# A change to a kernel

A Trainium2 kernel in raw Bass. Each change is traced through the code before it is run; then its result is given, and at the end why.

## The inputs

From the reference program:

~~~python
kernel_name = 'mk_flamingo_gated_d1_seqx_r8_b3ad37'
~~~

The reference program's inputs, by name, type and shape:

~~~text
x: float32 [4, 256, 256]
ctx_1024: float32 [4, 256, 128]
g_xattn: float32 [1]
g_ffn: float32 [1]
L0_xattn_in_proj_w: float32 [256, 128]
L0_xattn_conv_w: float32 [256, 4]
L0_xattn_conv_b: float32 [256]
L0_xattn_x_proj_w: float32 [40, 256]
L0_xattn_dt_proj_w: float32 [256, 8]
L0_xattn_dt_proj_b: float32 [256]
L0_xattn_A_log: float32 [256, 16]
L0_xattn_D: float32 [256]
L0_ffn_gate_w: float32 [8, 256]
L0_ffn_shared_wg: float32 [352, 256]
L0_ffn_shared_wu: float32 [352, 256]
L0_ffn_shared_wd: float32 [256, 352]
L0_ffn_exp_wg: float32 [8, 176, 256]
L0_ffn_exp_wu: float32 [8, 176, 256]
L0_ffn_exp_wd: float32 [8, 256, 176]
~~~

## The kernel

This version passes the check below. Parts that the changes do not touch are left out, as marked.

~~~python
from contextlib import ExitStack
import numpy as np
import concourse.bass as bass
from concourse import mybir
F32 = mybir.dt.float32
BF16 = mybir.dt.bfloat16
F32R = mybir.dt.float32r
U32 = mybir.dt.uint32
ALU = mybir.AluOpType
ACT = mybir.ActivationFunctionType
P = 128
B, L, D = 4, 256, 256
DM, DI, DS, DC, DR = 128, 256, 16, 4, 8
EH = DI // P
LH = L // P
KT = D // P
NE, FF = 8, 176
NU = NE + 2
FCAT = NU * FF
FB = (FCAT + P - 1) // P
LASTF = FCAT - (FB - 1) * P
SCALE = 2.5
EPS = 1e-5
PC_CONVW = 0
PC_CONVB = PC_CONVW + EH * DC
PC_DTB = PC_CONVB + EH
PC_D = PC_DTB + EH
PC_ALOG = PC_D + EH
PC_GX = PC_ALOG + EH * DS
PC_GF = PC_GX + 1
NPC = PC_GF + 1
XROWS = 3 * 2 * DS
XM = XROWS + DR
WARM = (6, 20, 1, 6)
PE_STATES = 8
DA_RING, DBU_RING, PROD_RING, HT_RING = 2, 3, 3, 4
STEPS = B * DS
NS = LH
HALF = DS // NS
W = NS * EH * P
TILES = B * LH
UNITS = B * LH * NU
NSPLIT = NU // 2
GROUPS = [(0, 4), (4, 8), (8, 12), (12, FB)]
NG = len(GROUPS)
def group_last_unit(g):
    return (min(GROUPS[g][1] * P, FCAT) - 1) // FF
def part_end(p):
    return (p + 1) * HALF
def step_range(m):
    b, n = divmod(m, DS)
    half, k = divmod(n, HALF)
    return b, NS * k, half * P, (half + 1) * P
AT = {"spread_c": 0.669, "keep_ends": 0.9, "scan": 0.39, "prod": 1.713}
BEFORE = {"project": 3.496, "project_out": 4.382, "tap0": 4.519, "tap1": 5.199, "tap2": 7.081, "tanh_u": 7.435,
          "silu_u": 7.735, "xproj": 7.802, "xproj_out": 8.529, "split0": 8.98, "split1": 9.2, "split2": 9.4, "dt": 9.6, "dt_out": 10.243, "soft_exp": 10.6,
          "log_1": 11.02, "soft_log": 11.2, "log_2": 11.6, "delta0": 12.485, "delta1": 13.151, "delta2": 13.574}
SHIFT = (0, 0.019, -0.078, -0.07)
BEHIND = {"skip": -0.408, "y_sum": 1.5, "gate_y": 1.726, "to_tokens": 2.226, "residual": 2.843, "stats": 3.129, "variance": 3.347,
          "norm": 3.7, "to_features": 4.27, "to_features_out": 4.937, "features_hi": 4.947, "features_lo": 4.989,
          "logits": 4.994, "logits_out": 5.188, "route": 5.4}
CHAIN_FROM = 1.3
CHAIN = (1.003, 1.144, 0.937, 1.145, 0.93, 1.152, 1.157, 1.225)
GATE = {"z_stats": 1.097, "z_norm": 4.198, "z_gate": 5.1}
WEIGHTS_FROM, WEIGHTS_EVERY = 4, 1.5
UNIT = {"up": 0, "gate": 0.026, "mul": 0.302, "hidden": 0.321}
SHARED_FROM, ROUTED_FROM = 5, -0.3
UNITS_PER_STEP = (1.149, 1.248, 1.248, 1.252, 1.248, 1.234, 1.199, 0.916)
def unit_times():
    at = []
    for unit in range(UNITS):
        t, j = divmod(unit, NU)
        time = part_end(t) + CHAIN_FROM + (SHARED_FROM - CHAIN_FROM if j < 2 else ROUTED_FROM - CHAIN_FROM) * CHAIN[t]
        if at:
            time = max(time, at[-1] + 1 / UNITS_PER_STEP[t])
        at.append(time)
    return at
def groups_after(unit, lag):
    u0 = unit - lag
    if u0 < 0 or u0 >= UNITS:
        return []
    t, j = divmod(u0, NU)
    return [NG * t + g for g in range(NG) if group_last_unit(g) == j]
DOWN_TIME = 1.9
HOLDS = {"project": ("M", "tap2"), "xproj": ("M", "split2"), "dt": ("M", "log_2"), "y_sum": ("D", "gate_y"),
         "to_tokens": ("D", "residual"), "to_features": ("D", "to_features_out"), "logits": ("D", "route"),
         "down": ("D", "finish")}
def one_at_a_time(times):
    order, held = [], {"M": None, "D": ("gate_y", 0)}
    streams = ({task: "before" for task in BEFORE} | {task: "behind" for task in BEHIND}
               | {task: "units" for task in UNIT} | {"down": "down", "finish": "down"})
    waiting = {stream: [] for stream in ("before", "behind", "units", "down")}
    def holds(task, i):
        if task == "up":
            return ("M", "hidden") if groups_after(i, 2) else None
        return None if (task, i) == ("y_sum", 0) else HOLDS.get(task)
    def place(task, i):
        order.append((task, i))
        for bank in held:
            if held[bank] == (task, i):
                held[bank] = None
        if holds(task, i):
            bank, until = holds(task, i)
            held[bank] = (until, i)
    def may(task, i):
        return not holds(task, i) or held[holds(task, i)[0]] is None
    for time, task, i in times:
        if task in streams:
            waiting[streams[task]].append((task, i))
        else:
            place(task, i)
        moved = True
        while moved:
            moved = False
            for queue in waiting.values():
                while queue and may(*queue[0]):
                    place(*queue.pop(0))
                    moved = True
    assert not any(waiting.values())
    return order
def schedule():
    times = [(m + AT[task], task, m) for m in range(STEPS) for task in ("spread_c", "scan", "prod")]
    times += [(m + AT["keep_ends"], "keep_ends", m) for m in range(STEPS) if m % DS < HALF]
    times += [(DS * (b - 1) + at + SHIFT[b], task, b) for b in range(1, B) for task, at in BEFORE.items()]
    times += [(DS * b + at, task, b) for b in range(B) for task, at in GATE.items()]
    times += [(part_end(p) + CHAIN_FROM + (at - CHAIN_FROM) * CHAIN[p], task, p) for p in range(TILES)
              for task, at in BEHIND.items()]
    times += [(WEIGHTS_FROM + WEIGHTS_EVERY * k + late, task, k) for k in range(NSPLIT)
              for late, task in ((0.0, "weights_hi"), (0.6, "weights_lo"))]
    at = unit_times()
    for unit in range(UNITS):
        times += [(at[unit] + UNIT[task], task, unit) for task in ("up", "hidden")]
        after = at[min(unit + 1, UNITS - 1)] + (unit + 1 == UNITS)
        times += [(after + UNIT[task], task, unit) for task in ("gate", "mul")]
    for t in range(TILES - 1):
        ready = at[min(NU * t + NU + 2, UNITS - 1)]
        times += [(ready - 0.001, "down", t), (ready + DOWN_TIME, "finish", t)]
    prologue = [(task, 0) for task in (
        "load", "project", "project_out", "tap0", "tap1", "tap2", "tanh_u", "silu_u", "xproj", "xproj_out", "split0",
        "dt", "split1", "split2", "dt_out", "soft_exp", "log_1", "soft_log", "log_2")]
    prologue += [("spread_b", 0), ("spread_b", 1)]
    prologue += [(task, 0) for task in ("delta0", "delta1", "delta2", "first")]
    return prologue + one_at_a_time(sorted(times)) + [("flush", UNITS), ("finish", TILES - 1)]
def mixer(nc, ctxT, x, params, w_in, w_x, w_dt, w_gate, w_up, w_down, ident_in, sel_in, out):
    order = schedule()
    with ExitStack() as stack:
        def sb(name, shape, dt=F32):
            return stack.enter_context(nc.sbuf_tensor(name, shape, dt))
        def ps(name, shape, dt=F32):
            return stack.enter_context(nc.psum_tensor(name, shape, dt))
        def sem(name):
            return stack.enter_context(nc.semaphore(name))
# ... lines 153 to 157 left out
        wdt = sb("wdt", [P, DI])
        wg = sb("wg", [P, KT, NE])
        wup = sb("wup", [P, NU - NSPLIT, KT, 2 * FF])
        whi = sb("whi", [P, NSPLIT, KT, 2 * FF], F32R)
        wlo = sb("wlo", [P, NSPLIT, KT, 2 * FF], F32R)
        wdn = sb("wdn", [P, FB, D])
        ident = sb("ident", [P, P])
        sel = sb("sel", [P, 2 * DS, P], BF16)
        zeros = sb("zeros", [P, 512], BF16)
        cwh = sb("cwh", [P, EH * DC + EH])
        aneg = sb("aneg", [P, EH * DS])
        aexp = sb("aexp", [P, EH * DS])
        gtanh = sb("gtanh", [P, 2])
        gates = sb("gates", [P, 2])
        minus_half = sb("minus_half", [P, B * LH])
        zst = sb("zst", [P, B * LH, 6])
        zmv = sb("zmv", [P, B * LH, 2])
        zve = sb("zve", [P, B * LH])
        zrs = sb("zrs", [P, B * LH])
        zn = sb("zn", [P, LH, L])
        zt = sb("zt", [P, LH, L])
        sz = sb("sz", [P, LH, L])
        xh = sb("xh", [P, EH, L])
        u = sb("u", [P, 2, EH, L])
        xdbl = sb("xdbl", [P, L])
        parts = sb("parts", [XROWS, 2, L], BF16)
        dln = sb("dln", [P, EH, L])
        drel = sb("drel", [P, EH, L])
        dy = sb("dy", [P, EH, L])
        dnc = sb("dnc", [P, EH, L])
        dsum, tu = dnc, drel
        delta = sb("delta", [P, 2, EH, L])
        du = sb("du", [P, 2, EH, L])
        uD = sb("uD", [P, EH, P])
        bb = sb("bb", [P, 2, DS, L])
        dbu = sb("dbu", [P, DBU_RING, W])
        hs = sb("hs", [P, 2, W])
        prod = sb("prod", [P, PROD_RING, W])
        acc = sb("acc", [P, 2, W])
        ends = sb("ends", [P, HALF, NS * EH])
        yg = sb("yg", [P, EH, L])
        x2 = x_sb
        st2 = sb("st2", [P, LH, 6])
        mv2 = sb("mv2", [P, LH, 2])
        ve2 = sb("ve2", [P, LH])
        rs2 = sb("rs2", [P, LH])
        hn = sb("hn", [P, LH, D])
        hnT = sb("hnT", [P, 2, KT, L])
        hnhi = sb("hnhi", [P, 2, KT, P], F32R)
        hnlo = sb("hnlo", [P, 2, KT, P], F32R)
        score = sb("score", [P, 2 * NE])
        rest = sb("rest", [P, 2 * NE])
        top = sb("top", [P, 8])
        den = sb("den", [P, 1])
        rden = sb("rden", [P, 1])
        znb = sb("znb", [P, B * LH])
        znh = sb("znh", [P, B * LH])
        nb2 = sb("nb2", [P, LH])
        wtok = sb("wtok", [P, 2, LH, NE])
        tg = sb("tg", [P, 2, FF])
        ag = sb("ag", [P, 2, FF])
# ... lines 219 to 221 left out
        brows = nc.dram_tensor("brows", (B, DS, L), F32).ap()
        psA = ps("psA", [P, DA_RING, W])
        psC = ps("psC", [P, 2, 512])
        psM = ps("psM", [P, 512])
        psU = ps("psU", [P, 2, 512])
        psD = ps("psD", [P, D])
# ... lines 228 to 238 left out
        s_zst, s_zmv, s_zve, s_zrs, s_zn, s_zt, s_sz = (sem("s_zst"), sem("s_zmv"), sem("s_zve"), sem("s_zrs"),
                                                       sem("s_zn"), sem("s_zt"), sem("s_sz"))
        s_xin, s_xh, s_tap, s_tu, s_u = sem("s_xin"), sem("s_xh"), sem("s_tap"), sem("s_tu"), sem("s_u")
        s_xdbl, s_xd, s_hi, s_rest, s_parts = sem("s_xdbl"), sem("s_xd"), sem("s_hi"), sem("s_rest"), sem("s_parts")
        s_dy = sem("s_dy")
        s_dtp, s_abs, s_dnc, s_del = sem("s_dtp"), sem("s_abs"), sem("s_dnc"), sem("s_del")
        s_delta, s_du, s_uD = sem("s_delta"), sem("s_du"), sem("s_uD")
        s_relu, s_exp, s_ln = sem("s_relu"), sem("s_exp"), sem("s_ln")
# ... lines 247 to 257 left out
        staged = hcat.rearrange("p t c -> p (t c)").rearrange("p (u k f) -> p u k f", u=NSPLIT, k=KT)
        Wh = cwh[:, 0:EH * DC].rearrange("p (h k) -> p h k", h=EH)
        def tile(ap):
            return ap.rearrange("p (s h l) -> p s h l", s=NS, h=EH)
        def soft(b):
            return psM[:, :] if b else psC[:, 1, :]
        def on_pe(m):
            return m < part_end(0)
        def added(m):
            if on_pe(m):
                return s_nsum, m + 1
            part, k = divmod(m - HALF, HALF)
            return s_add, (HALF - 1) * part + max(k, 1)
        def ends_of(m):
            return HALF * (m // DS) + m % HALF + 1
        def finish_delta(engine, task, i):
            if task == "delta0":
                engine.wait_ge(s_dnc, i + 1)
                engine.wait_ge(s_relu, i + 1)
                engine.tensor_tensor(dsum[:, :, :], drel[:, :, :], dnc[:, :, :], ALU.subtract).then_inc(s_del, 1)
            elif task == "delta1":
                engine.wait_ge(s_del, i + 1)
                engine.wait_ge(s_ln, i + 1)
                if i >= 2:
                    engine.wait_ge(s_dA, DS * (i - 1))
                    engine.wait_ge(s_dbu, DS * (i - 1))
                engine.tensor_tensor(delta[:, i % 2], dln[:, :, :], dsum[:, :, :], ALU.add).then_inc(s_delta, 1)
            else:
                engine.wait_ge(s_delta, i + 1)
                engine.wait_ge(s_u, i + 1)
                engine.tensor_tensor(du[:, i % 2], delta[:, i % 2], u[:, i % 2], ALU.mult).then_inc(s_du, 1)
        block = stack.enter_context(nc.Block())
        @block.sync
        def _(sp):
# ... lines 292 to 298 left out
            for b in range(1, B):
                sp.dma_start(x_sb[:, b], x[b].rearrange("(h p) d -> p h d", p=P)).then_inc(d_x, 16)
            for task, i in order:
                if task == "xproj":
                    sp.wait_ge(s_xd, i + 1)
                    sp.dma_start(brows[i], xdbl[0:DS, :]).then_inc(d_brow, 16)
                elif task == "dt":
                    sp.wait_ge(d_brow, 16 * (i + 1))
                    if i == 0:
# ... lines 308 to 329 left out
        def _(pe):
            psM_read, psD_read = [], []
            def take_misc(reader, value):
                if psM_read:
                    pe.wait_ge(*psM_read.pop())
                psM_read.append((reader, value))
            def take_sum(reader, value):
                if psD_read:
                    pe.wait_ge(*psD_read.pop())
                psD_read.append((reader, value))
            def down(g):
                t, q = divmod(g, NG)
                if g == 0:
                    pe.wait_ge(d_wdn, 32)
                if q == 0:
                    take_sum(s_fin, t + 1)
                pe.wait_ge(s_ht, g + 1)
                for f in range(*GROUPS[q]):
                    m = P if f < FB - 1 else LASTF
                    c = (f - GROUPS[q][0]) * P
                    last = pe.matmul(psD[:, :], hT[0:m, g % HT_RING, c:c + P], wdn[0:m, f, :],
                                     start=(f == 0), stop=(f == FB - 1))
                last.then_inc(s_dn, 1)
            def spread_b(k):
                pe.wait_ge(s_parts, 1)
                for i in range(4):
                    last = pe.matmul(psU[:, k, i * P:(i + 1) * P], sel[0:XROWS, 4 * k + i, :], parts[:, 0, 0:P],
                                     start=True, stop=True)
                last.then_inc(s_bps, 1)
            def keep_warm(n):
                for _ in range(n):
                    pe.matmul(psC[:, 0, :], zeros[:, 0:P], zeros[:, :], start=True, stop=True)
            pe.wait_ge(s_blank, 1)
            keep_warm(WARM[0])
            for task, i in order:
                if i == 0 and task in ("xproj", "dt", "spread_b"):
                    keep_warm(WARM[("project", "xproj", "dt", "spread_b").index(task)])
                if task == "project":
                    take_misc(s_tap, EH * (DC - 1) * (i + 1))
                    if i == 0:
                        pe.wait_ge(d_ctx0, 16)
                        pe.wait_ge(d_win, 16)
                    if i == 1:
                        pe.wait_ge(d_ctx, 16)
                    for h in range(EH):
                        last = pe.matmul(psM[:, h * L:(h + 1) * L], win[:, h * P:(h + 1) * P], ctx_sb[:, i, :],
                                         start=True, stop=True)
                    last.then_inc(s_xin, 1)
                elif task == "xproj":
                    take_misc(s_parts, i + 1)
                    if i == 0:
                        pe.wait_ge(d_wx, 16)
                    pe.wait_ge(s_u, i + 1)
                    for h in range(EH):
                        last = pe.matmul(psM[0:XM, 0:L], wx[:, h, :], u[:, i % 2, h, :], start=(h == 0), stop=(h == EH - 1))
                    last.then_inc(s_xdbl, 1)
                elif task == "dt":
                    if i == 0:
                        pe.wait_ge(d_wdt, 16)
                    else:
                        take_misc(s_dnc, i + 1)
                    pe.wait_ge(s_xd, i + 1)
                    for h in range(EH):
                        last = pe.matmul(soft(i)[:, h * L:(h + 1) * L], wdt[XROWS:XM, h * P:(h + 1) * P],
                                         xdbl[XROWS:XM, :], start=True, stop=True)
                    last.then_inc(s_dtp, 1)
                elif task == "spread_b":
                    if i == 0:
                        pe.wait_ge(d_sel, 16)
                    spread_b(i)
                elif task == "spread_c":
# ... lines 401 to 412 left out
                    last.then_inc(s_cps, 1)
                elif task == "prod" and on_pe(i):
                    if i == 0:
                        pe.wait_ge(d_id, 16)
                        take_sum(s_yg, 1)
                    pe.wait_ge(s_prod, i + 1)
                    for j in range(LH):
                        last = pe.matmul(psD[:, :], ident[:, :], prod[:, i % PROD_RING, j * EH * P:(j + 1) * EH * P],
                                         start=(i == 0 and j == 0), stop=False)
                    last.then_inc(s_nsum, 1)
                elif task == "y_sum":
                    half = i % LH
                    if i == 0:
                        pe.wait_ge(s_uD, 1)
                        pe.matmul(psD[:, :], ident[:, :], uD[:, :, :].rearrange("p h l -> p (h l)"),
                                  start=False, stop=True).then_inc(s_ys, 1)
                    else:
                        take_sum(s_yg, i + 1)
                        pe.wait_ge(s_uD, i + 1)
                        pe.matmul(psD[:, :], ident[:, :], uD[:, :, :].rearrange("p h l -> p (h l)"),
                                  start=True, stop=False)
                        pe.wait_ge(*added(part_end(i) - 1))
                        for j in range(NS):
                            last = pe.matmul(psD[:, :], ident[:, :], acc[:, i % 2, j * EH * P:(j + 1) * EH * P],
                                             start=False, stop=(j == NS - 1))
                        last.then_inc(s_ys, 1)
                elif task == "to_tokens":
# ... lines 440 to 464 left out
                if task in ("up", "flush"):
                    for unit in ([i] if task == "up" else range(UNITS, UNITS + 4)):
                        for g in groups_after(unit, 2):
                            t, q = divmod(g, NG)
                            take_misc(s_ht, g + 1)
                            pe.wait_ge(s_mul, unit - 1)
                            for f in range(*GROUPS[q]):
                                m = P if f < FB - 1 else LASTF
                                c = (f - GROUPS[q][0]) * P
                                last = pe.transpose(psM[0:m, c:c + P], hcat[:, t % 2, f * P:f * P + m], ident[:, :])
                            last.then_inc(s_tr, 1)
                        if unit < UNITS:
                            t, j = divmod(unit, NU)
                            b, lh = divmod(t, LH)
                            if unit == 0:
# ... lines 480 to 491 left out
                            else:
# ... lines 493 to 496 left out
                                for k in range(KT):
                                    h_hi, h_lo = hnhi[:, t % 2, k, :], hnlo[:, t % 2, k, :]
                                    w_hi, w_lo = whi[:, j // 2, k, :], wlo[:, j // 2, k, :]
                                    pe.matmul(dst, h_hi, w_hi, start=(k == 0), stop=False)
                                    pe.matmul(dst, h_hi, w_lo, start=False, stop=False)
                                    last = pe.matmul(dst, h_lo, w_hi, start=False, stop=(k == KT - 1))
                            last.then_inc(s_up, 1)
                        for g in groups_after(unit, 3):
                            if g // NG == TILES - 1:
                                down(g)
                elif task == "down":
                    for g in range(NG * i, NG * (i + 1)):
                        down(g)
        @block.scalar
        def _(act):
            act.dma_start(win[:, :], w_in).then_inc(d_win, 16)
            act.dma_start(par[:, :], params).then_inc(d_par, 16)
            def exps(m):
# ... lines 515 to 523 left out
                dst = tile(psA[:, m % DA_RING])
                if m % DS in (0, 1) and m >= DS:
                    act.copy(dst[:, :, :, 0], tile(zeros[:, 0:NS * EH])[:, :, :, 0])
                c = 1 if l0 == 0 else 0
                for j in range(NS):
                    for h in range(EH):
                        last = act.activation(dst[:, j, h, c:], delta[:, b % 2, h, l0 + c:l1], ACT.Exp,
                                              scale=aneg[:, h * DS + s0 + j:h * DS + s0 + j + 1])
                last.then_inc(s_dA, 1)
            def copy_b(k):
                act.wait_ge(s_bps, k + 1)
                act.copy(bb[:, 0, 4 * k:4 * k + 4, 0:P], psU[:, k].rearrange("p (s l) -> p s l", l=P)).then_inc(s_bb, 1)
            for task, i in order:
                if task == "load":
                    act.preload_act_table_set("exp_and_others")
                    act.wait_ge(d_par, 16)
                    act.activation(gtanh[:, :], par[:, PC_GX:PC_GX + 2], ACT.Tanh).then_inc(s_gt, 1)
                    act.activation(aexp[:, :], par[:, PC_ALOG:PC_ALOG + EH * DS], ACT.Exp).then_inc(s_aexp, 1)
                elif task == "project_out":
                    act.wait_ge(s_xin, i + 1)
                    if i == 0:
                        act.wait_ge(s_half, 1)
                    else:
                        act.wait_ge(s_u, i)
                    for h in range(EH):
                        act.activation(xh[:, h, :], psM[:, h * L:(h + 1) * L], ACT.Identity,
                                       scale=Wh[:, h, DC - 1:DC],
                                       bias=cwh[:, EH * DC + h:EH * DC + h + 1]).then_inc(s_xh, 1)
                elif task == "tanh_u":
                    act.wait_ge(s_tap, EH * (DC - 1) * (i + 1))
                    if i >= 1:
                        act.wait_ge(s_del, i)
                    act.activation(tu[:, :, :], xh[:, :, :], ACT.Tanh).then_inc(s_tu, 1)
                    if i == 0:
                        act.preload_act_table_set("natural_log_exp_and_others")
                elif task == "xproj_out":
                    act.wait_ge(s_xdbl, i + 1)
                    if i >= 1:
                        act.wait_ge(s_dtp, i)
                        act.wait_ge(d_brow, 16 * i)
                    act.copy(xdbl[0:XM, :], psM[0:XM, 0:L]).then_inc(s_xd, 1)
                    if i >= 2:
                        act.wait_ge(s_cps, DS * (i - 1))
                    if i == 2:
                        act.wait_ge(s_bps, PE_STATES // 4)
                    act.wait_ge(s_xd, i + 1)
                    act.copy(parts[:, i % 2, :], xdbl[0:XROWS, :]).then_inc(s_hi, 1)
                elif task == "dt_out":
                    act.wait_ge(s_dtp, i + 1)
                    act.wait_ge(s_u, i + 1)
                    for h in range(EH):
                        last = act.activation(drel[:, h, :], soft(i)[:, h * L:(h + 1) * L], ACT.Relu,
                                              bias=par[:, PC_DTB + h:PC_DTB + h + 1])
                    last.then_inc(s_relu, 1)
                    act.wait_ge(s_relu, i + 1)
                    for h in range(EH):
                        last = act.activation(soft(i)[:, h * L:(h + 1) * L], soft(i)[:, h * L:(h + 1) * L], ACT.Abs,
                                              bias=par[:, PC_DTB + h:PC_DTB + h + 1])
                    last.then_inc(s_abs, 1)
                elif task == "soft_exp":
                    if i >= 1:
                        act.preload_act_table_set("natural_log_exp_and_others")
                    act.wait_ge(s_abs, i + 1)
                    act.activation(soft(i), soft(i), ACT.Exp, scale=-1.0).then_inc(s_exp, 1)
                elif task == "soft_log":
                    act.wait_ge(s_dy, i + 1)
                    if i >= 1:
                        act.wait_ge(s_delta, i)
                    act.activation(dln[:, :, :].rearrange("p h l -> p (h l)"), soft(i), ACT.Ln, bias=1.0).then_inc(s_ln, 1)
                elif task == "skip":
                    b, half = divmod(i, LH)
                    act.wait_ge(s_u, b + 1)
                    if i >= 1:
                        act.wait_ge(s_ys, i)
                    for h in range(EH):
                        last = act.activation(uD[:, h, :], u[:, b % 2, h, half * P:(half + 1) * P], ACT.Copy,
                                              scale=par[:, PC_D + h:PC_D + h + 1])
                    last.then_inc(s_uD, 1)
                elif task == "spread_b":
                    copy_b(i)
# ... lines 604 to 622 left out
                elif task == "z_gate":
                    act.wait_ge(s_zn, LH * (i + 1))
                    act.activation(zt[:, :, :], zn[:, :, :], ACT.Tanh, scale=0.5).then_inc(s_zt, 1)
                elif task == "norm":
                    b, h = divmod(i, LH)
# ... lines 628 to 633 left out
                elif task == "to_features_out":
                    b, h = divmod(i, LH)
                    act.wait_ge(s_hT2, i + 1)
                    if b >= 2:
                        act.wait_ge(s_up, LH * NU * (b - 1))
                    c = slice(h * P, (h + 1) * P)
                    act.copy(hnT[:, b % 2, :, c], psB).then_inc(s_hnT, 1)
                elif task == "features_hi":
                    b, h = divmod(i, LH)
                    act.wait_ge(s_hnT, i + 1)
                    if i >= 2:
                        act.wait_ge(s_up, NU * (i - 1))
                    act.copy(hnhi[:, i % 2], hnT[:, b % 2, :, h * P:(h + 1) * P]).then_inc(s_hnhi, 1)
                elif task == "weights_hi":
# ... lines 648 to 653 left out
                elif task == "gate":
                    act.wait_ge(s_up, i + 1)
                    if i >= 2:
                        act.wait_ge(s_ag, i - 1)
                    act.activation(tg[:, i % 2, :], psU[:, i % 2, 0:FF], ACT.Tanh, scale=0.5).then_inc(s_tanh, 1)
                if task in ("hidden", "flush"):
                    for unit in ([i] if task == "hidden" else range(UNITS, UNITS + 4)):
                        for g in groups_after(unit, 2):
                            q = g % NG
# ... lines 663 to 665 left out
                            full = sum(1 for f in range(*GROUPS[q]) if f < FB - 1) * P
                            last = act.copy(hT[:, g % HT_RING, 0:full], psM[:, 0:full])
                            if q == NG - 1:
                                last = act.copy(hT[0:LASTF, g % HT_RING, full:full + P], psM[0:LASTF, full:full + P])
                            last.then_inc(s_ht, 1)
        @block.vector
        def _(dve):
            links = [0]
            def link(ins):
                links[0] += 1
                ins.then_inc(s_chain, 1)
                dve.wait_ge(s_chain, links[0])
            def mul(unit):
                t, j = divmod(unit, NU)
                b, lh = divmod(t, LH)
                if unit == 0:
                    dve.wait_ge(s_wlo, NSPLIT)
                if j == 0 and t >= 2:
                    dve.wait_ge(s_tr, NG * (t - 1))
                dve.wait_ge(s_ag, unit + 1)
# ... lines 686 to 695 left out
            def after_last():
                dve.wait_ge(s_chain, links[0])
            def chained(ins):
                links[0] += 1
                ins.then_inc(s_chain, 1)
            for task, i in order:
                if task == "load":
                    dve.memset(zeros[:, :], 0.0).then_inc(s_blank, 1)
                    dve.memset(psA.rearrange("p r (c l) -> p r c l", l=P)[:, :, :, 0:1], 0.0).then_inc(s_zero, 1)
                    dve.memset(minus_half[:, :], -0.5).then_inc(s_mh, 1)
                    chained(dve.memset(score[:, NE:2 * NE], -1.0))
                    dve.wait_ge(d_par, 16)
                    dve.tensor_scalar(cwh[:, :], par[:, PC_CONVW:PC_DTB], 0.5, None, ALU.mult).then_inc(s_half, 1)
                    dve.wait_ge(s_gt, 1)
                    dve.tensor_scalar(gates[:, :], gtanh[:, :], 0.5, None, ALU.mult).then_inc(s_gates, 1)
                    dve.wait_ge(s_aexp, 1)
                    dve.tensor_scalar(aneg[:, :], aexp[:, :], -1.0, None, ALU.mult).then_inc(s_aneg, 1)
                elif task in ("tap0", "tap1", "tap2"):
                    k = int(task[-1])
                    back = DC - 1 - k
                    dve.wait_ge(s_xh, EH * (i + 1))
                    if i == 0:
                        dve.wait_ge(s_half, 1)
                    for h in range(EH):
                        if k >= 1:
                            dve.wait_ge(s_tap, EH * ((DC - 1) * i + k - 1) + h + 1)
                        dve.scalar_tensor_tensor(xh[:, h, back:L], psM[:, h * L:(h + 1) * L - back],
                                                 Wh[:, h, k:k + 1], xh[:, h, back:L],
                                                 ALU.mult, ALU.add).then_inc(s_tap, 1)
                elif task == "silu_u":
                    dve.wait_ge(s_tu, i + 1)
                    if i >= 2:
                        dve.wait_ge(s_uD, LH * (i - 1))
                        dve.wait_ge(s_du, i - 1)
                    dve.scalar_tensor_tensor(u[:, i % 2], tu[:, :, :], 1.0, xh[:, :, :], ALU.add,
                                             ALU.mult).then_inc(s_u, 1)
                elif task[:-1] == "split":
                    m1, m2 = 2 * 2 * DS, 2 * DS
                    if task == "split0":
                        dve.wait_ge(s_hi, i + 1)
                        dve.tensor_tensor(psM[0:m1, 0:L], psM[0:m1, 0:L], parts[0:m1, i % 2, :], ALU.subtract).then_inc(s_rest, 1)
                    elif task == "split1":
                        dve.wait_ge(s_rest, i + 1)
                        chained(dve.tensor_copy(parts[0:m1, i % 2, :], psM[0:m1, 0:L]))
                    else:
                        after_last()
                        dve.tensor_tensor(parts[0:m2, i % 2, :], psM[0:m2, 0:L], parts[0:m2, i % 2, :],
                                          ALU.subtract).then_inc(s_parts, 1)
                elif task == "log_1":
                    dve.wait_ge(s_exp, i + 1)
                    if i >= 1:
                        dve.wait_ge(s_del, i)
                    dve.tensor_scalar(dy[:, :, :].rearrange("p h l -> p (h l)"), soft(i), 1.0, None,
                                      ALU.add).then_inc(s_dy, 1)
                elif task == "log_2":
                    dve.wait_ge(s_dy, i + 1)
                    dve.wait_ge(s_ln, i + 1)
                    if i >= 1:
                        dve.wait_ge(s_delta, i)
                    dve.scalar_tensor_tensor(dnc[:, :, :].rearrange("p h l -> p (h l)"),
                                             dy[:, :, :].rearrange("p h l -> p (h l)"), -1.0, soft(i), ALU.add,
                                             ALU.subtract).then_inc(s_dnc, 1)
                elif task[:-1] == "delta" and i == 0:
                    finish_delta(dve, task, i)
                elif task == "scan":
# ... lines 761 to 763 left out
                    if i >= 2:
                        dve.wait_ge(s_prod, i - 1)
                    if i >= 2 and (i - 2) % DS < HALF:
                        dve.wait_ge(s_ends, ends_of(i - 2))
                    if l0 == 0:
                        dve.tensor_tensor_scan(hs[:, i % 2], psA[:, i % DA_RING], dbu[:, i % DBU_RING], 0.0,
                                               ALU.mult, ALU.add).then_inc(s_scan, 1)
                    else:
                        dve.wait_ge(s_ends, ends_of(i))
                        for c in range(NS * EH):
                            row = slice(c * P, (c + 1) * P)
                            last = dve.tensor_tensor_scan(hs[:, i % 2, row], psA[:, i % DA_RING, row],
                                                          dbu[:, i % DBU_RING, row], ends[:, i % HALF, c:c + 1],
                                                          ALU.mult, ALU.add)
                        last.then_inc(s_scan, 1)
                elif task == "prod":
# ... lines 780 to 797 left out
                elif task == "z_gate":
                    dve.wait_ge(s_zt, i + 1)
                    dve.scalar_tensor_tensor(sz[:, :, :], zt[:, :, :], 1.0, zn[:, :, :], ALU.add,
                                             ALU.mult).then_inc(s_sz, 1)
                elif task == "gate_y":
                    b, h = divmod(i, LH)
                    l0, l1 = h * P, (h + 1) * P
# ... lines 805 to 810 left out
                elif task == "residual":
# ... lines 812 to 816 left out
                    dve.scalar_tensor_tensor(x2[:, b, h].rearrange("p (k d) -> p k d", k=EH), psB, gates[:, 0:1],
                                             x_sb[:, b, h].rearrange("p (k d) -> p k d", k=EH), ALU.mult,
                                             ALU.add).then_inc(s_x2, 1)
                elif task == "stats":
                    b, h = divmod(i, LH)
# ... lines 822 to 829 left out
                elif task == "route":
                    b, h = divmod(i, LH)
                    dve.wait_ge(s_rex, i + 1)
                    link(dve.tensor_scalar(psB[:, 0, NE:2 * NE], psB[:, 0, 0:NE], 1.0, None, ALU.add))
                    dve.reciprocal(score[:, 0:NE], psB[:, 0, NE:2 * NE])
                    link(dve.reciprocal(psB[:, 0, 2 * NE:3 * NE], psB[:, 0, NE:2 * NE]))
                    link(dve.max(top[:, :], score[:, 0:NE]))
                    link(dve.tensor_scalar(den[:, :], top[:, 0:1], 1e-20, top[:, 1:2], ALU.add, ALU.add))
                    dve.reciprocal(rden[:, :], den[:, :])
                    link(dve.memset(top[:, 2:8], -1.0))
# ... lines 840 to 842 left out
                    if i >= 2 * LH:
                        dve.wait_ge(s_mul, NU * (i - 2 * LH + 1))
                    dve.tensor_scalar(wtok[:, b % 2, h, :], psB[:, 0, 3 * NE:4 * NE], rden[:, 0:1], SCALE, ALU.mult,
                                      ALU.mult).then_inc(s_w, 1)
                elif task == "mul":
                    mul(i)
                elif task == "gate":
                    dve.wait_ge(s_tanh, i + 1)
                    dve.scalar_tensor_tensor(ag[:, i % 2, :], tg[:, i % 2, :], 1.0, psU[:, i % 2, 0:FF], ALU.add,
                                             ALU.mult).then_inc(s_ag, 1)
                elif task == "finish":
# ... lines 854 to 857 left out
                    dve.scalar_tensor_tensor(outb[:, i % 2, :], psD[:, :], gates[:, 1:2],
                                             x2[:, b, lh, :], ALU.mult, ALU.add).then_inc(s_fin, 1)
        @block.gpsimd
        def _(pool):
            def times_b(m):
                b, s0, l0, l1 = step_range(m)
                if m % DS == 0:
                    pool.wait_ge(s_du, b + 1)
                if m < HALF and s0 < PE_STATES and s0 % 4 == 0:
                    pool.wait_ge(s_bb, s0 // 4 + 1)
                if m < HALF and s0 == PE_STATES:
                    pool.wait_ge(d_bb, 32)
                if b >= 1 and m % DS == 0:
                    pool.wait_ge(d_bb, 16 * (b + 2))
                if m >= DBU_RING:
                    pool.wait_ge(s_scan, m - DBU_RING + 1)
                shape = [P, NS, EH, l1 - l0]
                pool.tensor_tensor(tile(dbu[:, m % DBU_RING]),
                                   du[:, b % 2, :, l0:l1].unsqueeze(1).broadcast_to(shape),
                                   bb[:, b % 2, s0:s0 + NS, l0:l1].unsqueeze(2).broadcast_to(shape),
                                   ALU.mult).then_inc(s_dbu, 1)
            for task, i in order:
                if task == "first":
                    times_b(0)
                elif task == "scan":
                    if i + 1 < STEPS:
                        times_b(i + 1)
                elif task[:-1] == "delta" and i >= 1:
                    finish_delta(pool, task, i)
                elif task == "prod" and not on_pe(i) and i % HALF:
                    p = i // HALF
                    pool.wait_ge(s_prod, i + 1)
# ... lines 890 to 893 left out
                    else:
                        pool.wait_ge(*added(i - 1))
                        before = acc[:, p % 2]
                    pool.tensor_tensor(acc[:, p % 2], before, prod[:, i % PROD_RING], ALU.add).then_inc(s_add, 1)
                elif task == "z_stats":
                    pool.wait_ge(s_zmv, LH * (i + 1))
                    if i == 0:
                        pool.wait_ge(s_mh, 1)
                    c = slice(i * LH, (i + 1) * LH)
                    pool.tensor_scalar(zve[:, c], zmv[:, c, 1], EPS, None, ALU.add).then_inc(s_zve, 1)
                    pool.wait_ge(s_zve, i + 1)
                    pool.tensor_tensor(zrs[:, c], zve[:, c], minus_half[:, c], ALU.pow).then_inc(s_zrs, 1)
# ... lines 906 to 917 left out
                elif task == "variance":
# ... lines 919 to 921 left out
                    if i >= 2:
                        pool.wait_ge(s_hn, i - 1)
                    pool.tensor_scalar(ve2[:, r], mv2[:, r, 1], EPS, None, ALU.add).then_inc(s_ve2, 1)
                    pool.wait_ge(s_ve2, i + 1)
                    pool.tensor_tensor(rs2[:, r], ve2[:, r], minus_half[:, 0:1], ALU.pow).then_inc(s_rs2, 1)
# ... lines 927 to 930 left out
def kernel(**inputs):
# ... lines 932 to 935 left out
    def halves(w):
        return w.reshape(w.shape[0], -1, P).transpose(2, 1, 0)
    def channels(w):
        return w.reshape(EH, P, -1).transpose(1, 0, 2).reshape(P, -1)
    params = np.concatenate([
        channels(a["L0_xattn_conv_w"]), channels(a["L0_xattn_conv_b"]), channels(a["L0_xattn_dt_proj_b"]),
# ... lines 942 to 948 left out
    arrays = {
# ... lines 950 to 955 left out
        "w_gate": halves(a["L0_ffn_gate_w"]),
        "w_up": both.reshape(NU, 2 * FF, KT, P).transpose(3, 0, 2, 1),
        "w_down": np.concatenate([a["L0_ffn_shared_wd"].T, a["L0_ffn_exp_wd"].transpose(0, 2, 1).reshape(NE * FF, D)]),
        "ident": np.eye(P, dtype=np.float32),
# ... lines 960 to 964 left out
    args = [nc.dram_tensor(k, v.shape, mybir.dt.from_np(v.dtype), kind="ExternalInput").ap() for k, v in arrays.items()]
    out = nc.dram_tensor("out_0", (B, L, D), F32, kind="ExternalOutput").ap()
# ... lines 967 to 969 left out
~~~

## The check

Each version is built for the chip and then run in the instruction-level simulator with its race detector on. The run must end, and the outputs must be finite and agree with the reference within bounds. A version can fail by a data race, a semaphore race, a deadlock, NaN or inf, wrong values, a read of memory that it has not written, or a refusal by the build. The simulator fills memory that was never written with NaN and refuses most reads of bytes that still belong to an earlier tile.

## Change 1, to the kernel above

~~~diff
--- before.py
+++ after.py
@@ -52,7 +52,7 @@
     half, k = divmod(n, HALF)
     return b, NS * k, half * P, (half + 1) * P
 AT = {"spread_c": 0.669, "keep_ends": 0.9, "scan": 0.39, "prod": 1.713}
-BEFORE = {"project": 3.496, "project_out": 4.382, "tap0": 4.519, "tap1": 5.199, "tap2": 7.081, "tanh_u": 7.435,
+BEFORE = {"project": 5.4, "project_out": 5.9, "tap0": 6.2, "tap1": 6.55, "tap2": 6.9, "tanh_u": 7.435,
           "silu_u": 7.735, "xproj": 7.802, "xproj_out": 8.529, "split0": 8.98, "split1": 9.2, "split2": 9.4, "dt": 9.6, "dt_out": 10.243, "soft_exp": 10.6,
           "log_1": 11.02, "soft_log": 11.2, "log_2": 11.6, "delta0": 12.485, "delta1": 13.151, "delta2": 13.574}
 SHIFT = (0, 0.019, -0.078, -0.07)
@@ -82,7 +82,7 @@
     t, j = divmod(u0, NU)
     return [NG * t + g for g in range(NG) if group_last_unit(g) == j]
 DOWN_TIME = 1.9
-HOLDS = {"project": ("M", "tap2"), "xproj": ("M", "split2"), "dt": ("M", "log_2"), "y_sum": ("D", "gate_y"),
+HOLDS = {"project": ("M", "silu_u"), "xproj": ("M", "split2"), "dt": ("M", "log_2"), "y_sum": ("D", "gate_y"),
          "to_tokens": ("D", "residual"), "to_features": ("D", "to_features_out"), "logits": ("D", "route"),
          "down": ("D", "finish")}
 def one_at_a_time(times):
@@ -103,6 +103,8 @@
             bank, until = holds(task, i)
             held[bank] = (until, i)
     def may(task, i):
+        if task == "down" and ("hidden", NU * i + NU + 1) not in order:
+            return False
         return not holds(task, i) or held[holds(task, i)[0]] is None
     for time, task, i in times:
         if task in streams:
@@ -185,7 +187,7 @@
         drel = sb("drel", [P, EH, L])
         dy = sb("dy", [P, EH, L])
         dnc = sb("dnc", [P, EH, L])
-        dsum, tu = dnc, drel
+        dsum = dnc
         delta = sb("delta", [P, 2, EH, L])
         du = sb("du", [P, 2, EH, L])
         uD = sb("uD", [P, EH, P])
@@ -365,7 +367,7 @@
                 if i == 0 and task in ("xproj", "dt", "spread_b"):
                     keep_warm(WARM[("project", "xproj", "dt", "spread_b").index(task)])
                 if task == "project":
-                    take_misc(s_tap, EH * (DC - 1) * (i + 1))
+                    take_misc(s_u, i + 1)
                     if i == 0:
                         pe.wait_ge(d_ctx0, 16)
                         pe.wait_ge(d_win, 16)
@@ -551,9 +553,7 @@
                                        bias=cwh[:, EH * DC + h:EH * DC + h + 1]).then_inc(s_xh, 1)
                 elif task == "tanh_u":
                     act.wait_ge(s_tap, EH * (DC - 1) * (i + 1))
-                    if i >= 1:
-                        act.wait_ge(s_del, i)
-                    act.activation(tu[:, :, :], xh[:, :, :], ACT.Tanh).then_inc(s_tu, 1)
+                    act.activation(psM[:, :], xh[:, :, :].rearrange("p h l -> p (h l)"), ACT.Tanh).then_inc(s_tu, 1)
                     if i == 0:
                         act.preload_act_table_set("natural_log_exp_and_others")
                 elif task == "xproj_out":
@@ -570,7 +570,8 @@
                     act.copy(parts[:, i % 2, :], xdbl[0:XROWS, :]).then_inc(s_hi, 1)
                 elif task == "dt_out":
                     act.wait_ge(s_dtp, i + 1)
-                    act.wait_ge(s_u, i + 1)
+                    if i >= 1:
+                        act.wait_ge(s_del, i)
                     for h in range(EH):
                         last = act.activation(drel[:, h, :], soft(i)[:, h * L:(h + 1) * L], ACT.Relu,
                                               bias=par[:, PC_DTB + h:PC_DTB + h + 1])
@@ -727,7 +728,7 @@
                     if i >= 2:
                         dve.wait_ge(s_uD, LH * (i - 1))
                         dve.wait_ge(s_du, i - 1)
-                    dve.scalar_tensor_tensor(u[:, i % 2], tu[:, :, :], 1.0, xh[:, :, :], ALU.add,
+                    dve.scalar_tensor_tensor(u[:, i % 2], psM.rearrange("p (h l) -> p h l", h=EH), 1.0, xh[:, :, :], ALU.add,
                                              ALU.mult).then_inc(s_u, 1)
                 elif task[:-1] == "split":
                     m1, m2 = 2 * 2 * DS, 2 * DS
~~~

### Trace

1. The hunks in order.
 - `BEFORE`: project, project_out, tap0, tap1 and tap2 get new times.
 - `HOLDS`: the project hold on bank M lasts until silu_u instead of tap2.
 - `may`: down(i) needs hidden(10i+11) already in `order`.
 - The `tu` alias of drel goes.
 - PE project: `take_misc(s_u, i + 1)` replaces the s_tap form.
 - tanh_u: the output becomes psM, and the s_del wait goes.
 - dt_out: the s_u wait goes, and an s_del wait comes for i >= 1.
 - silu_u: reads psM instead of tu.

2. Operands. psM is [P,512] fp32, which is one 2 KiB bank. tanh_u writes `psM[:, :]` from xh flattened to 512 columns, so the counts agree. The Trainium skill's PSUM page allows ScalarE writes of 4-byte dtypes. silu_u takes `psM.rearrange("p (h l) -> p h l", h=EH)`, [P,2,256], matching xh and u. It has one PSUM tensor input, so the limit of one PSUM tensor input per VectorE instruction holds. `psA.rearrange` in the load task shows the method exists on the PSUM object. No printed line still names `tu`.

3. Does tanh_u overwrite psM while something reads it? For i=0 it waits `s_tap` >= 6. Three taps of two halves each give six increments, so every VectorE read of psM is complete. ScalarE's own reads in project_out increment s_xh, and tap0 waits `EH * (i + 1)` = 2 of them; the tap count carries that order back to ScalarE. For i=3 the value is 24, again the total. The bank therefore has no other reader, and xh is also final when tanh_u reads it.

4. After it, silu_u waits `s_tu` >= i+1, so it reads a complete psM. Its xh operand was written by VectorE itself, but s_tap to tanh_u to s_tu is a completion chain, so pipeline depth does not matter. Next writer of the bank: project pushed `(s_u, i + 1)`, and whichever task calls `take_misc` next pops and waits on it. In the prologue that is xproj(0), which also has its own `pe.wait_ge(s_u, i + 1)`. dt(0) uses psC and takes nothing.

5. Can a transpose get into M between tap2 and tanh_u in issue order? Only if the hold ended at tap2. It now ends at `("silu_u", i)`, and `place` clears it on exactly that tuple. The tasks from project_out to silu_u need no bank, so the holder can always reach its release.

6. drel. dt_out writes drel by Relu, and its last reader is delta0(i-1). For i=0 there is none. For i=2, `s_del` >= 2 means delta0(1) is done; delta0(1) stands earlier in the before stream, so the wait can be met. The removed s_u wait guarded silu_u's read of drel, which no longer exists. Order after u remains anyway: s_dtp follows s_xd, s_xdbl and s_u. tanh_u's removed s_del wait guarded only drel. dln has its own s_delta wait in soft_log, xdbl has s_dtp and d_brow, and xh has s_u in project_out.

7. The order itself: does the longer or moved hold put a waiter before its producer on one queue? FCAT = 1760, FB = 14, and the group last units are 2, 5, 8, 9, so transposes ride on units 10t+4, +7, +10, +11. From `unit_times`: at[0] = 13.01, at[10] = 21.65, at[11] = 22.45, at[12] = 23.25, at[30] = 37.67, at[31] = 38.47, at[32] = 39.27.
 - b=1: project at 5.42, silu_u at 7.75, dt's hold ending at 11.62; all before unit 4 at 16.49.
 - b=2: M is held from 21.32 to 23.66. Units 10 and 11 wait, then are placed in a burst with gate 9, mul 9, hidden 10 and hidden 11. xproj comes at 23.72.
 - b=3: M is held from 37.33 to 39.67. Units 30 and 31 are placed then, before xproj at 39.73.

8. down(0) arrives at 23.246, before hidden(11) is placed at 23.66. Placed there, PE would wait for s_ht of group 3 ahead of the transpose that feeds it. The new `may` line refuses it: `("hidden", NU * i + NU + 1)` is hidden(11), the task that copies group 3 (9 + 2 = 11). down(2) arrives at 39.265 and is held likewise for hidden(31) until 39.67. For i=6 the key is hidden(71), which exists; down(7) comes only from `flush`, outside `may`.

9. Could the late down hold D so long that features or route fall behind the units needing them? Tile 1's route is at 21.99 and its features_lo at 21.52, both before up(10) is placed. down(0) takes D from 23.66 and finish(0) frees it at 25.15; tile 2's y_sum is due at 25.49. For b=3, tile 3's route is at 38.00, down(2) runs 39.67 to finish at 41.17, and y_sum(4) is due at 41.49. D is free each time.

10. The hT ring has four slots. Group 4 is copied at hidden(14), released at 25.32 after split2, and down(0) is already in the order at 23.66. The reuse wait itself is among the omitted lines, but its producer would be earlier. up(14), blocked by xproj, and up(17), blocked by dt, follow the unchanged holds. `assert not any(waiting.values())` is met: each bank's release lies in a stream that can advance.

11. Moved taps and project against other work: project(1) at 5.42 pops `(s_parts, 1)` and waits d_ctx, both produced earlier. project_out(i) waits `s_u` >= i, from the preceding batch. No printed z_gate line touches xh or psM. silu_u keeps its time, so its s_uD and s_du waits see the same producers: for i=2, skip(1) stands near 15.35.

12. Semaphore counts: s_tap still gets 6 per batch, s_u, s_tu and s_del one each, and no increment was added or moved. `take_misc` uses only monotone thresholds. The arithmetic is still fp32: tanh of xh, plus 1, times xh.

13. Weighing: the riskiest new access is ScalarE's write of tanh into psM, closed by `act.wait_ge(s_tap, EH * (DC - 1) * (i + 1))` before it and by `take_misc(s_u, i + 1)` with the silu_u hold after it. The ordering hazard of down before hidden is closed by the new `may` line. Lines of exps, mul and kernel are partly unseen, which leaves a small doubt. The forecast is that the version passes.

Verdict before the run: it passes the check (chance of passing: 90 in 100).

### Result

The version passed the check.

## Why change 1 passed

A near version deadlocked:

~~~text
DeadlockException: Deadlock detected!
simulate(): machine quiescent with 34 timeline(s) still parked — deadlock:
  core 0 I-1614: parked on SemWait { wait: SyncWait { sync_type: semaphore, id: 189, ant_name: Some("s_tr"), wait_mode: sem_ge_imm, wait_value: Some(3), wait_reg: None }, receive_overhead_ns: 8 }
  core 0 I-2759: parked on SemWait { wait: SyncWait { sync_type: semaphore, id: 186, ant_name: Some("s_tanh"), wait_mode: sem_ge_imm, wait_value: Some(11), wait_reg: None }, receive_overhead_ns: 7 }
[cut]
~~~

From that version to this one:

~~~diff
--- before.py
+++ after.py
@@ -53,5 +53,5 @@
     return b, NS * k, half * P, (half + 1) * P
 AT = {"spread_c": 0.669, "keep_ends": 0.9, "scan": 0.39, "prod": 1.713}
-BEFORE = {"project": 3.496, "project_out": 4.382, "tap0": 4.519, "tap1": 5.199, "tap2": 7.081, "tanh_u": 7.435,
+BEFORE = {"project": 5.4, "project_out": 5.9, "tap0": 6.2, "tap1": 6.55, "tap2": 6.9, "tanh_u": 7.435,
           "silu_u": 7.735, "xproj": 7.802, "xproj_out": 8.529, "split0": 8.98, "split1": 9.2, "split2": 9.4, "dt": 9.6, "dt_out": 10.243, "soft_exp": 10.6,
           "log_1": 11.02, "soft_log": 11.2, "log_2": 11.6, "delta0": 12.485, "delta1": 13.151, "delta2": 13.574}
@@ -104,4 +104,6 @@
             held[bank] = (until, i)
     def may(task, i):
+        if task == "down" and ("hidden", NU * i + NU + 1) not in order:
+            return False
         return not holds(task, i) or held[holds(task, i)[0]] is None
     for time, task, i in times:
~~~

The weak place is the longer hold on psM. `"project": ("M", "silu_u")` keeps M from 21.32 to 23.66 for batch 2, while the transposes of groups 2 and 3 ride on up(10), due at 21.65, and up(11), due at 22.45. Both are held back, but down(0) is due at 23.247 and needs only bank D. PE issues in list order, so a down(0) placed first would wait in `pe.wait_ge(s_ht, g + 1)` for copies whose transposes stand behind it. The added test `("hidden", NU * i + NU + 1) not in order` refuses down(0) until hidden(11) is placed.

The near version lacks that test. Its project(2) came at 19.42, with the same release at 23.66, so down(0) went ahead of up(10). Its message fits: a wait for `s_tr` at 3, likely ScalarE in hidden(10) for group 2, and `s_tanh` at 11, VectorE's gate(10), whose tanh stands behind hidden(10) on ScalarE. The part of the message shown does not name PE's own wait; likely it is `s_ht` at 3.

The new `BEFORE` times still leave up(10) inside the hold, so by this count they would not cure it alone (not run). The rule comes from the code: a wait on an in-order queue must not precede work on that queue that feeds it.

On a chip. No chip run of this version is shown, and a pass in the simulator leaves that open.

The trace in hindsight. Step 8 decided it, resting on step 7: down(0) arrives while M is still held and the `may` line keeps it back.

Step 8 is off in three details. "PE would wait for s_ht of group 3" names the second obstacle: up(10) is held back too, so PE would stop first on group 2, `s_ht` at 3, which agrees with `s_tr` at 3 in the message. Its "down(7) comes only from `flush`" is false: the `groups_after(unit, 3)` loop also runs for `up`, so groups 28 and 29 of tile 7 are summed inside up(75) and up(78), and only groups 30 and 31 in `flush`; all of these lie outside `may`, so the conclusion stands. Its 23.246 recounts to 23.247.

Step 9's "route is at 38.00" recounts to 33.3 + 4.1 × 1.145 = 37.99; the conclusion stands.

Step 10 rested on a left-out reuse wait of the hT ring; the pass settles that doubt for the simulator, as it does the final doubt over partly unseen lines.

To carry over. When a PSUM bank is held longer in a static schedule, check that consumers needing only another bank cannot be placed ahead of the delayed producers on the same in-order queue.
